# A change to a kernel

A Trainium2 kernel in Tile. Each change is traced through the code before it is run; then its result is given, and at the end why.

## The inputs

The reference program's inputs, by name, type and shape:

~~~text
L0_attn_x_seq: float32 [4, 1024, 128]
L0_attn_Wq: float32 [128, 128]
L0_attn_bq: float32 [128]
L0_attn_Wk: float32 [128, 128]
L0_attn_bk: float32 [128]
L0_attn_Wv: float32 [128, 128]
L0_attn_bv: float32 [128]
L0_attn_gamma: float32 []
L0_ffn_w_router: float32 [8, 128]
L0_ffn_w1: float32 [8, 128, 176]
L0_ffn_w2: float32 [8, 176, 128]
L0_ffn_w3: float32 [8, 128, 176]
L0_c: float32 [4, 128]
L0_wmod: float32 [128, 768]
L1_attn_Wq: float32 [4, 128, 128]
L1_attn_bq: float32 [4, 128]
L1_attn_Wk: float32 [4, 128, 128]
L1_attn_bk: float32 [4, 128]
L1_attn_Wv: float32 [4, 128, 128]
L1_attn_bv: float32 [4, 128]
L1_attn_Wo: float32 [4, 128, 128]
L1_attn_bo: float32 [4, 128]
L1_attn_W1: float32 [4, 128, 512]
L1_attn_b1: float32 [4, 512]
L1_attn_W2: float32 [4, 512, 128]
L1_attn_b2: float32 [4, 128]
L1_attn_g1: float32 [4, 128]
L1_attn_be1: float32 [4, 128]
L1_attn_g2: float32 [4, 128]
L1_attn_be2: float32 [4, 128]
L1_attn_gf: float32 [128]
L1_attn_bef: float32 [128]
L1_ffn_Wr: float32 [128, 8]
L1_ffn_br: float32 [8]
L1_ffn_W1: float32 [8, 128, 256]
L1_ffn_b1: float32 [8, 256]
L1_ffn_W2: float32 [8, 256, 128]
L1_ffn_b2: float32 [8, 128]
L1_c: float32 [4, 128]
L1_wmod: float32 [128, 768]
L2_attn_W_write: float32 [128, 128]
L2_attn_W_read: float32 [128, 128]
L2_attn_W_beta: float32 [1, 128]
L2_attn_decay: float32 [1]
L2_ffn_Wr: float32 [128, 8]
L2_ffn_br: float32 [8]
L2_ffn_W1: float32 [8, 128, 512]
L2_ffn_b1: float32 [8, 512]
L2_ffn_W2: float32 [8, 512, 128]
L2_ffn_b2: float32 [8, 128]
L2_c: float32 [4, 128]
L2_wmod: float32 [128, 768]
L3_attn_Wq: float32 [128, 128]
L3_attn_bq: float32 [128]
L3_attn_Wk: float32 [128, 128]
L3_attn_bk: float32 [128]
L3_attn_Wv: float32 [128, 128]
L3_attn_bv: float32 [128]
L3_attn_Wa: float32 [1, 128]
L3_attn_ba: float32 [1]
L3_attn_Wb: float32 [1, 128]
L3_attn_bb: float32 [1]
L3_attn_Wg: float32 [128, 128]
L3_attn_bg: float32 [128]
L3_attn_Wo: float32 [128, 128]
L3_attn_bo: float32 [128]
L3_ffn_Wp1: float32 [128, 128]
L3_ffn_bp1: float32 [128]
L3_ffn_Wp2: float32 [128, 8]
L3_ffn_bp2: float32 [8]
L3_ffn_W1: float32 [8, 128, 256]
L3_ffn_b1: float32 [8, 256]
L3_ffn_W2: float32 [8, 256, 128]
L3_ffn_b2: float32 [8, 128]
L3_ffn_Wo: float32 [128, 128]
L3_ffn_bo: float32 [128]
L3_c: float32 [4, 128]
L3_wmod: float32 [128, 768]
~~~

## The kernel

This version passes the check below. Parts that the changes do not touch are left out, as marked.

~~~python
from contextlib import ExitStack
import numpy as np
import concourse.bass as bass
import concourse.tile as tile
from concourse import mybir
from concourse._compat import with_exitstack
F32 = mybir.dt.float32
I32 = mybir.dt.int32
AF = mybir.ActivationFunctionType
ALU = mybir.AluOpType
AX = mybir.AxisListType
P = 128
B = 4
T = 1024
NS = T // P
NT = B * T
NC = NT // 512
NTL = NT // P
E = 8
L0H = 176
L0J = E * L0H // P
L1L = 4
BIG = 3.0e38
def _layout(spec):
    at, n = {}, 0
    for name, width in spec:
        at[name] = (n, n + width)
        n += width
    return at, n
_CONST, _CONST_N = _layout(
    [("ident", P), ("mu", P), ("sl", P), ("lvl", 7 * P), ("e_ji", P), ("e_ij", P), ("row1", P),
     ("n128", 1), ("p1", 1), ("pidx", 1), ("iota8", E), ("rank8", E),
     ("hm", 4), ("hsel", 16), ("bm", P), ("vm", 4 * P)]
)
_COLS_SPEC = [(f"c{i}", B) for i in range(4)] + [("l0_bq", 1), ("l0_bk", 1)]
# ... lines 36 to 40 left out
_COLS, _COLS_N = _layout(_COLS_SPEC)
_ROWS, _ROWS_N = _layout(
# ... lines 43 to 59 left out
def _constants():
    i = np.arange(P)
    out = np.zeros((P, _CONST_N), np.float32)
    def put(name, a):
        lo, hi = _CONST[name]
        out[:, lo:hi] = np.asarray(a, np.float32).reshape(P, hi - lo)
    row, col = i[:, None], i[None, :]
    put("ident", row == col)
    put("mu", row <= col)
    put("sl", col < row)
    lvl = []
    for k in range(7):
        s = 1 << k
        lvl.append((row // (2 * s) == col // (2 * s)) & ((row // s) % 2 == 1) & ((col // s) % 2 == 0))
    put("lvl", np.stack(lvl, 1))
    put("e_ji", np.maximum(col - row, 0))
# ... lines 76 to 88 left out
    def __init__(self, kind, tile_):
        self.kind, self.t, self.free_at = kind, tile_, 0.0
class Flow:
    LATENCY = 0.12
    TABLE = 1.3
    SLACK = 0.1
    def __init__(self):
        self.clock = dict.fromkeys(("PE", "DVE", "ACT", "POOL", "SP"), 0.0)
        self.free, self.marks, self.table = {}, {}, None
    def stock(self, kind, tiles):
        self.free[kind] = [Buf(kind, t) for t in tiles]
    def give(self, *bufs):
        for b in bufs:
            b.free_at = self.at
            self.free[b.kind].append(b)
    def mark(self, key, later=0.0):
        self.marks[key] = self.at + later
    def _start(self, chain):
        want = chain["want"]
        if want is None:
            return chain["t"]
        what, arg = want
        if what in ("rank", "spawn"):
            return chain["t"]
        if what == "run":
            table, arg = arg
            late = self.TABLE if table and table != self.table else 0.0
            return min(max(self.clock[e], chain["t"]) for e in arg) + late
        if what == "wait":
            return max(chain["t"], self.marks[arg]) if arg in self.marks else None
        kind, n = arg
        have = self.free[kind]
# ... lines 121 to 123 left out
    def run(self, chains):
        live = [{"gen": g, "t": 0.0, "want": None, "rank": 0.0, "no": i} for i, g in enumerate(chains)]
        while live:
            ready, asked = [], set()
            for c in sorted(live, key=lambda c: (c["rank"], c["no"])):
                if c["want"] is not None and c["want"][0] == "take":
                    kind = c["want"][1][0]
                    if kind in asked:
                        continue
                    asked.add(kind)
                s = self._start(c)
                if s is not None:
                    ready.append((s, c))
            assert ready, [c["want"] for c in live]
            first = min(s for s, _ in ready)
            at, c = next((s, c) for s, c in ready if s <= first + self.SLACK)
            got = None
            if c["want"] is None or c["want"][0] == "rank":
                self.at = c["t"]
            elif c["want"][0] == "spawn":
                self.at = c["t"]
                live.append({"gen": c["want"][1], "t": c["t"], "want": None, "rank": c["rank"], "no": c["no"]})
            elif c["want"][0] == "run":
                end = c["t"]
                table, costs = c["want"][1]
                if table and table != self.table:
                    self.table = table
                    self.clock["ACT"] += self.TABLE
                for e, cost in costs.items():
                    self.clock[e] = max(self.clock[e], c["t"]) + cost
                    end = max(end, self.clock[e])
                c["t"] = self.at = end + self.LATENCY
            elif c["want"][0] == "wait":
                c["t"] = self.at = at
            else:
                kind, n = c["want"][1]
                self.free[kind].sort(key=lambda b: b.free_at)
                got = [self.free[kind].pop(0) for _ in range(n)]
                c["t"] = self.at = at
            try:
                c["want"] = c["gen"].send(got)
                if c["want"][0] == "rank":
                    c["rank"] = c["want"][1]
            except StopIteration:
                live.remove(c)
def run(table=None, **engines):
    return ("run", (table, engines))
def take(kind, n=1):
    return ("take", (kind, n))
def one(kind):
    (b,) = yield take(kind)
    return b
def rank(r):
    return ("rank", r)
def spawn(chain):
    return ("spawn", chain)
def wait(key):
    return ("wait", key)
def mm_len(n, m=P):
    return max(n, m) * 0.00167 + 0.01
def dve_len(n):
    return 0.16 + 0.00104 * n
def act_len(n):
    return 0.25 + 0.00083 * n
def pool_len(n):
    return 0.2 + 0.0021 * n
TR_LEN = 0.11
@with_exitstack
def adaln_stack_kernel(ctx: ExitStack, tc: tile.TileContext, a):
    nc = tc.nc
    V, S, G, PE = nc.vector, nc.scalar, nc.gpsimd, nc.tensor
    cp = ctx.enter_context(tc.tile_pool(name="const", bufs=1))
    dram = ctx.enter_context(tc.tile_pool(name="dram", bufs=1, space=bass.MemoryType.DRAM))
    lnp = ctx.enter_context(tc.tile_pool(name="norm", bufs=2))
    sm = ctx.enter_context(tc.tile_pool(name="small", bufs=2))
    psp = ctx.enter_context(tc.tile_pool(name="psum", bufs=6, space=bass.MemoryType.PSUM))
    acp = ctx.enter_context(tc.tile_pool(name="pacc", bufs=2, space=bass.MemoryType.PSUM))
    uid = [0]
    wk = None
    def new(pool, shape, tag, dt=F32, **kw):
        uid[0] += 1
        return pool.tile(shape, dt, tag=tag, name=f"{tag}_{uid[0]}", **kw)
    def work(tag, shape=(P, 512), **kw):
        return new(wk, list(shape), tag, **kw)
    def norm_tile(tag):
        return new(lnp, [P, 512], tag)
    def once(tag, shape, **kw):
        return new(wk, list(shape), tag, bufs=1, **kw)
    def small(tag, shape):
        return new(sm, list(shape), tag)
    def ps(shape=(P, 512)):
        t = new(psp, [P, 512], "ps")
        n = int(np.prod(shape[1:]))
        v = t[: shape[0], :n]
        if len(shape) == 3:
            v = v.rearrange("p (a b) -> p a b", a=shape[1])
        return v
    def acc():
        return new(acp, [P, 512], "acc")
    def mm(out, lhsT, rhs, start=True, stop=True):
        PE.matmul(out, lhsT, rhs, start=start, stop=stop)
    def rep(ap, n):
        return ap.unsqueeze(1).to_broadcast([ap.shape[0], n, ap.shape[1]])
    def spread(ap, n):
        return ap.unsqueeze(2).to_broadcast([ap.shape[0], ap.shape[1], n])
    def v4(t):
        return t.rearrange("p (a b) -> p a b", b=P)
    x = cp.tile([P, NT], F32, name="x")
    h = cp.tile([P, NT], F32, name="h")
    cst = cp.tile([P, _CONST_N], F32, name="cst")
    cols = cp.tile([P, _COLS_N], F32, name="cols")
    rows = cp.tile([P, _ROWS_N], F32, name="rows")
# ... lines 236 to 238 left out
    def K(name):
        lo, hi = _CONST[name]
        return cst[:, lo:hi]
    def C(name, k=0):
        lo, _ = _COLS[name]
        return cols[:, lo + k : lo + k + 1]
    def R(name):
        lo, hi = _ROWS[name]
        return rows[:, lo:hi]
    ident, mu, sl = K("ident"), K("mu"), K("sl")
    ones = cp.tile([P, P], F32, name="ones")
    V.memset(ones, 1.0)
    mean_w = cp.tile([P, P], F32, name="mean_w")
    V.memset(mean_w, 1.0 / P)
    eps5 = cp.tile([P, 1], F32, name="eps5")
    V.memset(eps5, 1e-5)
    mhalf = cp.tile([P, 4], F32, name="mhalf")
    G.memset(mhalf, -0.5)
    def steps(t):
        return t.rearrange("p (b n i) -> p b n i", b=B, n=NS)
    x4, h4 = steps(x), steps(h)
    def chunk(t, c):
        return t[:, c * 512 : (c + 1) * 512]
# ... lines 262 to 264 left out
    def load_weights(i, pool):
        n = (_W0["w2"][1], _W1_N, _W2_N, _W3_N)[i]
        t = new(pool, [P, n], f"w{i}", bufs=1)
        for lo in range(0, n, 2048):
            hi = min(lo + 2048, n)
            nc.sync.dma_start(t[:, lo:hi], a[f"w{i}"][:, lo:hi])
        wts[i] = t
    def W(i, name, k=None, width=P):
        lo, hi = (_W0, _W1, _W2, _W3)[i][name]
        return wts[i][:, lo:hi] if k is None else wts[i][:, lo + k * width : lo + (k + 1) * width]
    late = ExitStack()
    late.__enter__()
    wp1 = late.enter_context(tc.tile_pool(name="weights1", bufs=1))
    early = ExitStack()
    early.__enter__()
    wp0 = early.enter_context(tc.tile_pool(name="weights0", bufs=1))
    load_weights(0, wp0)
    mods = []
    with tc.tile_pool(name="modp", bufs=2) as mp:
        for i in range(4):
# ... lines 285 to 292 left out
            md = cp.tile([P, 6, B], F32, name=f"mod{i}")
# ... lines 294 to 296 left out
            for k in (2, 5):
# ... lines 298 to 304 left out
                V.tensor_tensor(md[:, k, :], ng, sg, ALU.mult)
            mods.append(md)
    load_weights(1, wp1)
    load_weights(2, cp)
    load_weights(3, cp)
    def bcast(col4, tiles=4):
        out = ps((P, tiles, P))
        for t in range(tiles):
            mm(out[:, t, :], col4[:, t : t + 1].to_broadcast([P, P]), ident)
        return out
    def colsum(sq, weight):
        out = ps((P, 4))
        for t in range(4):
            mm(out[:, t : t + 1], sq[:, t, :], weight[:, 0:1])
        return out
    def layernorm(src, dst, affine):
# ... lines 321 to 328 left out
        S.activation(sd, var, AF.Sqrt, bias=eps5)
# ... lines 330 to 334 left out
        if len(affine) == 1:
            S.activation(dst, v4(xn), AF.Identity, scale=affine[0][0], bias=affine[0][1])
        else:
            for t in range(4):
                S.activation(
                    dst[:, t, :], xn[:, t * P : (t + 1) * P], AF.Identity, scale=affine[t][0], bias=affine[t][1]
                )
    def mod_col(i, k, b):
        return mods[i][:, k, b : b + 1]
    def ln_step(i, n):
        layernorm(x4[:, :, n, :], h4[:, :, n, :], [(mod_col(i, 1, b), mod_col(i, 0, b)) for b in range(B)])
    def ln_chunk(i, c):
        b = c // 2
        layernorm(v4(chunk(x, c)), v4(chunk(h, c)), [(mod_col(i, 4, b), mod_col(i, 3, b))])
    def add_gated_step(i, n, val):
        for b in range(B):
            V.scalar_tensor_tensor(x4[:, b, n, :], val[:, b, :], mod_col(i, 2, b), x4[:, b, n, :], ALU.mult, ALU.add)
    def add_gated_chunk(i, c, val):
        V.scalar_tensor_tensor(chunk(x, c), val, mod_col(i, 5, c // 2), chunk(x, c), ALU.mult, ALU.add)
    def gather(idx, table, width, tag):
# ... lines 355 to 359 left out
        for b in range(B):
# ... lines 361 to 363 left out
            )
            out.append(w)
        return out
    def flow():
        return Flow()
    def banks():
        return [ps() for _ in range(6)] + [acc() for _ in range(2)]
    def stock(fl, kind, n, shape=(P, B, P), dt=F32):
        fl.stock(kind, [new(wk, list(shape), f"{kind}{i}", bufs=1, dt=dt) for i in range(n)])
    def norm_stock(fl, n):
        fl.stock("xt", [v4(norm_tile(("ln_xc", "ln_sq", "ln_xn")[i % 3])) for i in range(n)])
        for kind, shape in (("st", (P, 4, 6)), ("mv", (P, 4, 2)), ("ve", (P, 4)), ("rs", (P, 4))):
            stock(fl, kind, 2, shape)
    def flat(t):
        return t.rearrange("p a b -> p (a b)")
    def norm(fl, src, dst, affine):
# ... lines 380 to 382 left out
        yield run(PE=4 * TR_LEN)
# ... lines 384 to 386 left out
        yield run(ACT=act_len(512))
        S.copy(xt, p)
        fl.give(pb)
        st, mv = (yield from one("st")), (yield from one("mv"))
        ve, rs = (yield from one("ve")), (yield from one("rs"))
        yield run(DVE=4 * dve_len(P) + 5 * 0.16)
# ... lines 393 to 397 left out
        yield run(POOL=1.0)
        G.tensor_tensor(rs.t, ve.t, mhalf, ALU.pow)
        yield run(DVE=4 * dve_len(P))
# ... lines 401 to 407 left out
        yield run(PE=4 * TR_LEN)
# ... lines 409 to 411 left out
        if len(affine) == 1:
            yield run(ACT=act_len(512) + 0.1)
            S.activation(dst, p, AF.Identity, scale=affine[0][0], bias=affine[0][1])
        else:
            yield run(ACT=4 * act_len(P) + 0.4)
            for t in range(4):
                S.activation(dst[:, t, :], p[:, t, :], AF.Identity, scale=affine[t][0], bias=affine[t][1])
        fl.give(pb)
    def first_max(v, m, oh, r):
        n = v.shape[1]
        V.tensor_reduce(m, v, AX.X, ALU.max)
        V.tensor_tensor(oh, v, spread(m, E), ALU.is_equal)
        V.tensor_tensor(oh, oh, rep(K("rank8"), n), ALU.mult)
        V.tensor_reduce(r, oh, AX.X, ALU.max)
        V.tensor_tensor(oh, oh, spread(r, E), ALU.is_equal)
    def route_stock(fl):
        stock(fl, "rt", 2, (P, 4, B * E))
        stock(fl, "rm", 2, (P, 3, B))
        stock(fl, "gt", 2, (E, 512))
        fl.stock("gd", [dram.tile([E, 512], F32, name=f"gd{uid[0]}_{i}") for i in range(3)])
        uid[0] += 1
    def normalise(p, s):
        V.tensor_reduce(s, p, AX.X, ALU.add)
        V.reciprocal(s, s)
        V.tensor_tensor(p, p, spread(s, E), ALU.mult)
    def route(fl, n, wr, bias):
# ... lines 438 to 442 left out
        yield run(PE=4 * mm_len(E))
        for b in range(B):
            mm(lg[:, b, :], h4[:, b, n, :], wr)
        yield run(DVE=0.5)
        if bias is not None:
            V.tensor_tensor(p, lg, rep(bias, B), ALU.add)
            lg = p
        V.tensor_reduce(m, lg, AX.X, ALU.max)
        V.tensor_tensor(p if bias is None else rest, lg, spread(m, E), ALU.subtract)
        fl.give(pb)
        if bias is None:
            yield run("exp", ACT=0.3)
            S.activation(p, p, AF.Exp)
# ... lines 456 to 462 left out
            V.tensor_tensor(p, p, oh1, ALU.mult)
        else:
            ex = yield from one("ex")
            yield run("exp", ACT=0.3)
# ... lines 467 to 477 left out
        yield run(PE=4 * TR_LEN)
# ... lines 479 to 481 left out
        yield run(ACT=act_len(512))
        S.copy(gt.t, pb.t[:E, :])
        fl.give(pb)
        yield run(SP=0.2)
# ... lines 486 to 488 left out
    def l0():
# ... lines 490 to 509 left out
        V.tensor_copy(dw, pw[:, P - 1 : P])
        V.tensor_tensor(pw[:, :P], pw[:, :P], mu, ALU.mult)
        dec, grow, g128 = pw[:, :P], pw[:, P : 2 * P], pw[:, 2 * P :]
        fl = flow()
        psum = banks()
        fl.stock("ps", psum[:7])
        fl.stock("po", psum[7:])
        norm_stock(fl, 3)
        route_stock(fl)
        fl.stock("o", [v4(norm_tile(tag)) for tag in ("ln_xc", "ln_sq", "ln_xn")])
        for kind, n in (("q", 2), ("k", 1), ("kd", 2), ("at", 2), ("qs", 2)):
            stock(fl, kind, n)
        stock(fl, "va", 2, (P, B, P + 1))
# ... lines 523 to 529 left out
        def affine(k):
            return [(mod_col(0, k + 1, b), mod_col(0, k, b)) for b in range(B)]
        def prep(w):
            for n in range(w, NS, 2):
                yield rank(n - 2)
                yield from norm(fl, x4[:, :, n, :], h4[:, :, n, :], affine(0))
                yield from prep_step(n)
        def prep_step(n):
# ... lines 538 to 546 left out
            va, kd = (yield from one("va")), (yield from one("kd"))
            pv, pk = yield take("ps", 2)
            yield run(PE=4 * mm_len(P) + 4 * TR_LEN)
            for b in range(B):
# ... lines 551 to 553 left out
            yield run(DVE=dve_len(512), ACT=act_len(512))
            V.tensor_tensor(va.t[:, :, :P], v4(pv.t), rep(R("l0_bv"), B), ALU.add)
            S.activation(kd.t, v4(pk.t), AF.Copy, scale=dw)
            fl.give(pv, pk)
            at = yield from one("at")
            pb = yield from one("ps")
            yield run(PE=4 * mm_len(P))
            for b in range(B):
                mm(v4(pb.t)[:, b, :], kb.t[:, b, :], qb.t[:, b, :])
            yield run(DVE=dve_len(512))
            V.tensor_tensor(at.t, v4(pb.t), rep(dec, B), ALU.mult)
            fl.give(pb, kb)
            qs = None
            if n:
                qs = yield from one("qs")
                yield run(POOL=pool_len(512))
                G.tensor_tensor(qs.t, qb.t, rep(grow, B), ALU.mult)
            fl.give(qb)
            ready[n] = va, kd, at, qs
            fl.mark(("prep", n))
        def halves_of(pbs):
            return [pb.t[:, : 2 * (P + 1)].rearrange("p (a b) -> p a b", a=2) for pb in pbs]
        def state():
            for n in range(NS - 1):
                yield rank(n - 2)
                yield wait(("prep", n))
                va, kd, _, _ = ready[n]
                s = yield from one("s")
                pbs = yield take("ps", 2)
                yield run(PE=4 * mm_len(P + 1))
                for b in range(B):
                    mm(halves_of(pbs)[b // 2][:, b % 2, :], kd.t[:, b, :], va.t[:, b, :])
                yield run(DVE=2 * dve_len(2 * P + 2))
                for i, p in enumerate(halves_of(pbs)):
                    b2 = slice(2 * i, 2 * i + 2)
                    if n:
                        V.scalar_tensor_tensor(s.t[:, b2, :], states[n - 1].t[:, b2, :], g128, p, ALU.mult, ALU.add)
                    else:
                        V.tensor_copy(s.t[:, b2, :], p)
                fl.give(*pbs)
                states[n] = s
                fl.mark(("s", n))
        def attn():
            for n in range(NS):
                yield rank(n - 1)
                yield wait(("prep", n))
                va, kd, at, qs = ready.pop(n)
                if n:
                    yield wait(("s", n - 1))
                s = states[n - 1]
                o = yield from one("o")
                pbs = yield take("ps", 2)
                yield run(PE=(8 if n else 4) * mm_len(P + 1))
                for b in range(B):
                    p = halves_of(pbs)[b // 2][:, b % 2, :]
                    mm(p, at.t[:, b, :], va.t[:, b, :], True, n == 0)
                    if n:
                        mm(p, qs.t[:, b, :], s.t[:, b, :], False, True)
                rds = yield take("rd", 2)
                yield run(DVE=0.7)
                for rd, p in zip(rds, halves_of(pbs)):
                    V.tensor_scalar(rd.t, p[:, :, P], 1e-6, None, ALU.add)
                    V.reciprocal(rd.t, rd.t)
                yield run(ACT=4 * act_len(P))
                for b in range(B):
                    p = halves_of(pbs)[b // 2][:, b % 2, :P]
                    S.activation(o.t[:, b, :], p, AF.Copy, scale=rds[b // 2].t[:, b % 2 : b % 2 + 1])
                fl.give(*pbs, *rds, at)
                if n:
                    fl.give(qs)
                if n < NS - 1:
                    yield wait(("s", n))
                fl.give(va, kd)
                if n:
                    fl.give(s)
                pb = yield from one("ps")
                yield run(PE=4 * TR_LEN)
                for b in range(B):
                    PE.transpose(v4(pb.t)[:, b, :], o.t[:, b, :], ident)
                fl.give(o)
                yield run(DVE=4 * dve_len(P))
                add_gated_step(0, n, v4(pb.t))
                fl.give(pb)
                fl.mark(("x", n))
        def router():
            for n in range(NS):
                yield rank(n)
                yield wait(("x", n))
                yield from norm(fl, x4[:, :, n, :], h4[:, :, n, :], affine(3))
                gt, gd = yield from route(fl, n, W(0, "wr"), None)
                fl.give(gt)
                routed[n] = gd
                fl.mark(("routed", n))
        def gate_loads():
            for n in range(NS):
                yield rank(n)
                yield wait(("gates", n))
                yield wait(("routed", n))
                gd = routed.pop(n)
                for j in range(L0J):
                    g = yield from one("gate")
                    lo = j * P
                    cuts = [lo] + [e * L0H for e in range(E + 1) if lo < e * L0H < lo + P] + [lo + P]
                    yield run(SP=0.2 * len(cuts))
                    for c0, c1 in zip(cuts, cuts[1:]):
                        e = c0 // L0H
                        nc.sync.dma_start(g.t[c0 - lo : c1 - lo, :], gd.t[e, :].partition_broadcast(c1 - c0))
                    gates[n, j] = g
                    fl.mark(("gate", n, j), 3.0)
                fl.give(gd)
        def experts(w, ways):
            for i in range(w, NS * L0J, ways):
                n, j = divmod(i, L0J)
                yield rank(n + 4 + j / L0J)
                yield wait(("gate", n, j))
                hn = h4[:, :, n, :]
                u = yield from one("fu")
                pa, pb = yield take("ps", 2)
                yield run(PE=2 * mm_len(512))
                mm(v4(pa.t), W(0, "w1", j), hn)
                mm(v4(pb.t), W(0, "w3", j), hn)
                yield run("silu", ACT=act_len(512))
                S.activation(u.t, pa.t, AF.Silu)
                yield run(DVE=dve_len(512))
                V.tensor_tensor(u.t, u.t, pb.t, ALU.mult)
                fl.give(pa, pb)
                g = gates.pop((n, j))
                yield run(POOL=pool_len(512))
                G.tensor_tensor(u.t, u.t, g.t, ALU.mult)
                fl.give(g)
                if n not in pos:
                    pos[n] = None
                    pos[n] = [(yield from one("po")), 0]
                    fl.mark(("po", n))
                yield wait(("po", n))
                yield run(PE=mm_len(512))
                po, k = pos[n]
                mm(po.t, W(0, "w2", j), u.t, k == 0, k == L0J - 1)
                pos[n][1] += 1
                fl.give(u)
                if k == L0J - 1:
                    yield run(DVE=4 * dve_len(P))
                    for b in range(B):
                        V.scalar_tensor_tensor(
                            x4[:, b, n, :], v4(po.t)[:, b, :], mod_col(0, 5, b), x4[:, b, n, :], ALU.mult, ALU.add
                        )
                    fl.give(po)
        fl.run([state(), attn(), prep(0), prep(1), router(), gate_loads()] + [experts(w, 4) for w in range(4)])
    def l1_attn():
        y4 = h4
        fl = flow()
        for kind, n in (("q", 3), ("k", 3), ("kt", 2), ("v", 2), ("rb", 2), ("fe", 2), ("tmp", 2), ("rde", 1),
                        ("at", 8), ("y1", 2), ("fu", 3)):
            stock(fl, kind, n)
        psum = banks()
        fl.stock("ps", psum[:3])
        fl.stock("acc", psum[3:4])
        fl.stock("sp", psum[4:])
        norm_stock(fl, 3)
        fl.stock("z", [v4(norm_tile(tag)) for tag in ("ln_xc", "ln_sq", "ln_xn")])
        stock(fl, "qx", 2, (P, 4, B, P))
        stock(fl, "vz", 2, (P, B, 544))
        stock(fl, "rd", 2, (P, B, 16))
        for b in fl.free["vz"]:
            G.memset(b.t, 0.0)
        kv, ks = once("kv", (P, B, P)), once("ks", (P, B))
        ahead, behind = -3, 1
        def first():
            for n in range(NS):
                yield rank(n + ahead)
                yield from norm(fl, x4[:, :, n, :], y4[:, :, n, :], [(mod_col(1, 1, b), mod_col(1, 0, b)) for b in range(B)])
                fl.mark(("y", 0, n))
        def prep(which):
            for l in range(L1L):
                for n in range(which, NS, 2):
                    yield rank(l * NS + n + ahead)
                    yield wait(("y", l, n))
                    yield from prep_step(l, n)
        def prep_step(l, n):
            yn = y4[:, :, n, :]
            qb, kb = (yield from one("q")), (yield from one("k"))
            es = yield take("fe", 2)
            for e, o, nm in zip(es, (qb, kb), "qk"):
                pb = yield from one("ps")
                yield run(PE=mm_len(512))
                mm(v4(pb.t), W(1, "w" + nm, l), yn)
                yield run(DVE=dve_len(512), ACT=act_len(512))
                V.tensor_scalar(flat(e.t), pb.t, C(f"l1_b{nm}{l}"), 0.0, ALU.add, ALU.min)
                S.activation(flat(o.t), pb.t, AF.Relu, bias=C(f"l1_b{nm}{l}"))
                fl.give(pb)
            vb = yield from one("v")
            vp = yield from one("ps")
            yield run(PE=4 * mm_len(P))
            for b in range(B):
                mm(v4(vp.t)[:, b, :], y4[:, b, n, :], W(1, "wv", l))
            yield run("exp", ACT=2 * act_len(512))
            for e in es:
                S.activation(e.t, e.t, AF.Exp)
            yield run(POOL=2 * pool_len(512))
            for e, o in zip(es, (qb, kb)):
                G.tensor_tensor(o.t, o.t, e.t, ALU.add)
            fl.give(*es)
            q, k = qb.t, kb.t
            lo = _ROWS["l1_bv"][0] + l * P
            yield run(DVE=dve_len(512))
            V.tensor_tensor(vb.t, v4(vp.t), rep(rows[:, lo : lo + P], B), ALU.add)
            fl.give(vp)
            kt = yield from one("kt")
            kp = yield from one("ps")
            yield run(PE=4 * TR_LEN)
            for b in range(B):
                PE.transpose(v4(kp.t)[:, b, :], k[:, b, :], ident)
            yield run(ACT=act_len(512))
            S.copy(kt.t, v4(kp.t))
            fl.give(kp)
            if n or l:
                yield wait(("ks", l, n - 1) if n else ("ks", l - 1, NS - 1))
            qc = yield from one("tmp")
            cb = yield from one("ps")
            cum = v4(cb.t)
            yield run(PE=4 * mm_len(P))
            for b in range(B):
                mm(cum[:, b, :], kt.t[:, b, :], mu)
            if n:
                yield run(DVE=4 * dve_len(P) + 0.15)
                for b in range(B):
                    V.scalar_tensor_tensor(
                        qc.t[:, b, :], cum[:, b, :], ks[:, b : b + 1], q[:, b, :], ALU.add, ALU.mult
                    )
                V.tensor_tensor(ks, ks, cum[:, :, P - 1], ALU.add)
            else:
                yield run(DVE=dve_len(512) + 0.15)
                V.tensor_tensor(qc.t, cum, q, ALU.mult)
                V.tensor_copy(ks, cum[:, :, P - 1])
            fl.mark(("ks", l, n))
            fl.give(cb)
            rd = yield from one("rd")
            db = yield from one("ps")
            den = db.t[:, : B * 16].rearrange("p (a b) -> p a b", a=B)
            yield run(PE=4 * mm_len(16))
            for b in range(B):
                mm(den[:, b, :], qc.t[:, b, :], K("hsel"))
            fl.give(qc)
            yield run(DVE=0.8)
            V.tensor_scalar(rd.t, den, 1e-6, None, ALU.add)
            V.reciprocal(rd.t, rd.t)
            fl.give(db)
            rde = yield from one("rde")
            yield run(POOL=0.6)
            G.tensor_copy(rde.t.rearrange("p b (h e) -> p (b h) e", e=8), spread(rd.t.rearrange("p b h -> p (b h)"), 8))
            fl.give(rd)
            rb = yield from one("rb")
            rp = yield from one("ps")
            yield run(PE=4 * TR_LEN)
            for b in range(B):
                PE.transpose(v4(rp.t)[:, b, :], rde.t[:, b, :], ident)
            fl.give(rde)
            yield run(ACT=act_len(512))
            S.copy(rb.t, v4(rp.t))
            fl.give(rp)
            qx, vz = (yield from one("qx")), (yield from one("vz"))
            yield run(ACT=4 * act_len(512), POOL=4 * 0.45)
            for s in range(4):
                S.activation(qx.t[:, s, :, :], q, AF.Copy, scale=K("hm")[:, s : s + 1])
            for b in range(B):
                to = vz.t[:, b, :].rearrange("p (j r) -> p j r", r=136)[:, :, :P]
                G.tensor_copy(
                    to.rearrange("p j (g s) -> p j g s", s=32)[:, :, :, :8],
                    vb.t[:, b, :].rearrange("p (g j e) -> p j g e", g=4, j=4),
                )
            ready[l, n] = (qb, kb, kt, vb, rb, qx, vz)
            fl.mark(("prep", l, n))
        ready = {}
        ats, nums = {}, {}
        every = [(l, n) for l in range(L1L) for n in range(NS)]
        def scores():
            for l, n in every:
                yield rank(l * NS + n)
                yield wait(("prep", l, n))
                k, qx = ready[l, n][1].t, ready[l, n][5].t
                for b in range(B):
                    sps = yield take("sp", 4)
                    yield run(PE=mm_len(512) + 0.2)
                    for d in (2, 3, 1, 0):
                        g = slice(32 * d, 32 * d + 32)
                        mm(v4(sps[d].t), k[g, b, :], qx[g, :, b, :])
                    ats[l, n, b] = [sps, None, None]
                    fl.mark(("scores", l, n, b))
        def mask_dve():
            for l, n in every:
                yield rank(l * NS + n)
                for b in range(B):
                    yield wait(("scores", l, n, b))
                    sps = ats[l, n, b][0]
                    at3 = yield take("at", 3)
                    yield run(DVE=3 * dve_len(512))
                    for d in range(3):
                        V.tensor_tensor(at3[d].t, v4(sps[d].t), rep(mu, 4), ALU.mult)
                    fl.give(*sps[:3])
                    ats[l, n, b][1] = at3
                    fl.mark(("dve", l, n, b))
        def mask_act():
            for l, n in every:
                yield rank(l * NS + n)
                for b in range(B):
                    yield wait(("scores", l, n, b))
                    sp = ats[l, n, b][0][3]
                    a = yield from one("at")
                    yield run(ACT=act_len(512))
                    S.copy(a.t, v4(sp.t))
                    fl.give(sp)
                    yield run(POOL=pool_len(512))
                    G.tensor_tensor(a.t, a.t, rep(mu, 4), ALU.mult)
                    ats[l, n, b][2] = a
                    fl.mark(("act", l, n, b))
        def state():
            for l, n in every:
                yield rank(l * NS + n)
                yield wait(("prep", l, n))
                _, _, kt, vb, _, _, _ = ready[l, n]
                if n < NS - 1:
                    if n:
                        t = yield from one("tmp")
                    kp = yield from one("ps")
                    yield run(PE=4 * mm_len(P))
                    for b in range(B):
                        mm(v4(kp.t)[:, b, :], kt.t[:, b, :], vb.t[:, b, :])
                    if n:
                        yield run(DVE=dve_len(512))
                        V.tensor_tensor(t.t, v4(kp.t), rep(K("bm"), B), ALU.mult)
                        fl.give(kp)
                        yield wait(("inter", l, n))
                        yield run(POOL=pool_len(512))
                        G.tensor_tensor(kv, kv, t.t, ALU.add)
                        fl.give(t)
                    else:
                        if l:
                            yield wait(("inter", l - 1, NS - 1))
                        yield run(DVE=dve_len(512))
                        V.tensor_tensor(kv, v4(kp.t), rep(K("bm"), B), ALU.mult)
                        fl.give(kp)
                fl.give(kt, vb)
                fl.mark(("kv", l, n))
        def values():
            for l, n in every:
                yield rank(l * NS + n)
                nb = yield from one("acc")
                num = v4(nb.t)
                yield wait(("prep", l, n))
                if n:
                    yield wait(("kv", l, n - 1))
                    q = ready[l, n][0].t
                    yield run(PE=4 * mm_len(P))
                    for b in range(B):
                        PE.matmul(
                            num[:, b, :], kv[:, b, :], q[:, b, :], start=b == 0, stop=False, skip_group_check=True
                        )
                    fl.mark(("inter", l, n))
                for b in range(B):
                    yield wait(("dve", l, n, b))
                    yield wait(("act", l, n, b))
                    _, at3, a = ats.pop((l, n, b))
                    at4 = at3 + [a]
                    vz = ready[l, n][6].t
                    yield run(PE=4 * mm_len(P) + 0.3)
                    for s in range(4):
                        for d in (3, 2, 1, 0):
                            g = slice(32 * d, 32 * d + 32)
                            PE.matmul(
                                num[g, b, :], vz[:, b, s * P + 32 * d : s * P + 32 * d + 32], at4[d].t[:, s, :],
                                start=n == 0 and s == 0 and b == 0, stop=s == 3, skip_group_check=True,
                            )
                    fl.give(*at4)
                nums[l, n] = nb
                fl.mark(("num", l, n))
        def attn_out():
            for l, n in every:
                yield rank(l * NS + n)
                yield wait(("num", l, n))
                nb = nums.pop((l, n))
                qb, kb, kt, vb, rb, qx, vz = ready.pop((l, n))
                at = yield from one("tmp")
                yield run(DVE=dve_len(512))
                V.tensor_tensor(at.t, v4(nb.t), rb.t, ALU.mult)
                fl.give(nb, qb, kb, rb, qx, vz)
                z = yield from one("z")
                pb = yield from one("ps")
                yield run(PE=mm_len(512))
                mm(v4(pb.t), W(1, "wo", l), at.t)
                fl.give(at)
                yield run(DVE=dve_len(512))
                V.scalar_tensor_tensor(z.t, v4(pb.t), C(f"l1_bo{l}"), y4[:, :, n, :], ALU.add, ALU.add)
                fl.give(pb)
                ready["z", l, n] = z
                fl.mark(("z", l, n))
        def tail(which):
            for l in range(L1L):
                for n in range(which, NS, 2):
                    yield rank(l * NS + n + behind)
                    yield wait(("z", l, n))
                    yield from tail_step(l, n, ready.pop(("z", l, n)))
        def tail_step(l, n, z):
            y1 = yield from one("y1")
            yield from norm(fl, z.t, y1.t, [(C(f"l1_g1{l}"), C(f"l1_be1{l}"))])
            fl.give(z)
            po = yield from one("ps")
            for f in range(4):
                u = yield from one("fu")
                pb = yield from one("ps")
                yield run(PE=mm_len(512))
                mm(pb.t, W(1, "w1", 4 * l + f), flat(y1.t))
                yield run("gelu", ACT=act_len(512))
                S.activation(flat(u.t), pb.t, AF.Gelu, bias=C(f"l1_b1{l}", f))
                fl.give(pb)
                yield run(PE=mm_len(512))
                mm(po.t, W(1, "w2", 4 * l + f), flat(u.t), f == 0, f == 3)
                fl.give(u)
            yield run(DVE=dve_len(512))
            V.scalar_tensor_tensor(flat(y1.t), po.t, C(f"l1_b2{l}"), flat(y1.t), ALU.add, ALU.add)
            fl.give(po)
            yn = y4[:, :, n, :]
            yield from norm(fl, y1.t, yn, [(C(f"l1_g2{l}"), C(f"l1_be2{l}"))])
            fl.give(y1)
            fl.mark(("y", l + 1, n))
            if l == L1L - 1:
                o = yield from one("y1")
                yield from norm(fl, yn, o.t, [(C("l1_gf"), C("l1_bef"))])
                yield run(DVE=4 * dve_len(P))
                add_gated_step(1, n, o.t)
                fl.give(o)
        chains = [attn_out(), state(), values(), mask_dve(), mask_act(), scores()]
        fl.run(chains + [tail(0), tail(1), prep(0), prep(1), first()])
    def l1_ffn():
        fl = flow()
        psum = banks()
        fl.stock("ps", psum[:6])
        fl.stock("po", psum[6:])
        norm_stock(fl, 3)
        route_stock(fl)
        stock(fl, "ex", 2, (P, B, E))
        stock(fl, "fu", 6, (P, 512))
        stock(fl, "gate", 12, (P, 512))
        routed, gates, pos = {}, {}, {}
        def router():
            for n in range(NS):
                yield rank(n - 1)
# ... lines 1000 to 1009 left out
        def gate_loads():
            for n in range(NS):
                yield rank(n)
                yield wait(("gates", n))
                yield wait(("routed", n))
                gd = routed.pop(n)
                for e in range(E):
                    g = yield from one("gate")
# ... lines 1018 to 1022 left out
        def experts(w, ways):
            for i in range(w, NS * E, ways):
# ... lines 1025 to 1027 left out
                hn = h4[:, :, n, :]
                g = gates.pop((n, e))
                us = yield take("fu", 2)
                for j, u in enumerate(us):
                    pa = yield from one("ps")
# ... lines 1033 to 1055 left out
    def tri_inverse(fl, key, cl, w):
        lvl, lv = K("lvl"), {}
        def masks():
            for k in range(7):
                b = yield from one(f"lv{w}")
                yield run(POOL=pool_len(512))
                G.tensor_tensor(b.t, cl.t, rep(lvl[:, k * P : (k + 1) * P], B), ALU.mult)
                lv[k] = b
                fl.mark((key, k))
            fl.give(cl)
# ... lines 1066 to 1069 left out
        yield run(PE=4 * TR_LEN)
        for b in range(B):
            PE.transpose(v4(pb.t)[:, b, :], lv[0].t[:, b, :], ident)
        yield run(DVE=dve_len(512))
        V.tensor_tensor(ub.t, rep(ident, B), v4(pb.t), ALU.subtract)
        fl.give(lv[0], pb)
        for k in range(1, 7):
            yield wait((key, k))
            tb, db = (yield from one("iT")), (yield from one("iD"))
            pd, pt = yield take("ps", 2)
            yield run(PE=4 * mm_len(P) + 4 * TR_LEN)
            for b in range(B):
# ... lines 1082 to 1084 left out
            yield run(ACT=2 * act_len(512))
            S.copy(db.t, v4(pd.t))
            S.copy(tb.t, v4(pt.t))
            fl.give(pd, pt, lv[k])
            nb = yield from one("iU")
# ... lines 1090 to 1098 left out
    def log_sigmoid(out, v, tag):
        n = v.shape[1]
        t = small(tag + "t", (P, n))
        V.tensor_scalar(t, v, -1.0, None, ALU.mult)
        V.tensor_tensor(t, t, v, ALU.min)
        S.activation(t, t, AF.Exp)
        S.activation(t, t, AF.Ln, bias=ones[:, 0:1])
        V.scalar_tensor_tensor(out, v, 0.0, t, ALU.min, ALU.subtract)
    def delta_stock(fl, ways):
        fl.stock("ps", banks())
        norm_stock(fl, 3)
        for kind, n in (("iU", 2 * ways + 1), ("iT", ways), ("iD", ways), ("cl", ways)):
            stock(fl, kind, n)
        for w in range(ways):
            stock(fl, f"lv{w}", 2)
        stock(fl, "rn", ways, (P, 4))
        stock(fl, "ns", 2, (P, 4))
    def unit_keys(fl, src, kt, kf):
        pb = yield from one("ps")
        yield run(PE=4 * TR_LEN)
        for b in range(B):
            PE.transpose(v4(pb.t)[:, b, :], src[:, b, :], ident)
        yield run(ACT=act_len(512))
        S.copy(kt, v4(pb.t))
        fl.give(pb)
        st, mv = (yield from one("st")), (yield from one("mv"))
        ns, rn = (yield from one("ns")), (yield from one("rn"))
        yield run(DVE=4 * dve_len(P) + 7 * 0.16)
# ... lines 1127 to 1133 left out
        yield run(POOL=1.0)
        G.tensor_tensor(rn.t, ns.t, mhalf, ALU.pow)
        yield run(DVE=4 * dve_len(P))
# ... lines 1137 to 1140 left out
        yield run(PE=4 * TR_LEN)
        for b in range(B):
            PE.transpose(v4(pb.t)[:, b, :], kt[:, b, :], ident)
        yield run(ACT=act_len(512))
        S.copy(kf, v4(pb.t))
        fl.give(pb)
    def add_gated(fl, i, n, val):
        yield run(DVE=4 * dve_len(P))
        add_gated_step(i, n, val)
    def norms(fl, i, early, w):
        for n in range(w, NS, 2):
            yield rank(n - early)
            affine = [(mod_col(i, 1, b), mod_col(i, 0, b)) for b in range(B)]
            yield from norm(fl, x4[:, :, n, :], h4[:, :, n, :], affine)
            fl.mark(("h", n))
    def l2_attn():
# ... lines 1157 to 1161 left out
        S.activation(up, K("e_ji"), AF.Exp, scale=lg)
        V.tensor_tensor(up, up, mu, ALU.mult)
        de_row = once("l2_der", (P, P))
        S.activation(de_row, K("row1"), AF.Exp, scale=lg)
# ... lines 1166 to 1171 left out
        fl = flow()
# ... lines 1173 to 1179 left out
        def prep(w):
            for n in range(w, NS, ways):
                yield rank(n - 2)
                yield wait(("h", n))
                yield from prep_step(n, w)
        def prep_step(n, w):
# ... lines 1186 to 1209 left out
            for b in range(B):
                V.scalar_tensor_tensor(cl.t[:, b, :], gm[:, b, :], be.t[:, b : b + 1], lo, ALU.mult, ALU.mult)
            V.tensor_tensor(am.t, gm, rep(up, B), ALU.mult)
            fl.give(pb)
            kbd, kdw, kde = (yield from one("kbd")), (yield from one("kdw")), (yield from one("kde"))
            def side():
# ... lines 1216 to 1224 left out
                if n:
                    G.tensor_tensor(kde.t, kf.t, rep(de_row, B), ALU.mult)
                fl.give(kt, kf)
                fl.mark(("side", n))
# ... lines 1229 to 1246 left out
        def state():
            for n in range(NS):
# ... lines 1249 to 1270 left out
                if n < NS - 1:
# ... lines 1272 to 1277 left out
                    if n:
                        V.scalar_tensor_tensor(s.t, states[n - 1].t, ctd, v4(pb.t), ALU.mult, ALU.add)
                    else:
                        V.tensor_copy(s.t, v4(pb.t))
                    fl.give(pb)
# ... lines 1283 to 1285 left out
        def out():
            for n in range(NS):
                yield rank(n - 1)
                yield wait(("vn", n))
                _, _, am, _, _, kde = ready.pop(n)
                vn, s = news.pop(n), states[n - 1]
                o, o2 = (yield from one("o")), (yield from one("o2"))
                pb = yield from one("ps")
                yield run(PE=(8 if n else 4) * mm_len(P))
                for b in range(B):
                    mm(v4(pb.t)[:, b, :], vn.t[:, b, :], am.t[:, b, :], True, n == 0)
                    if n:
                        mm(v4(pb.t)[:, b, :], s.t[:, b, :], kde.t[:, b, :], False, True)
                yield run(ACT=act_len(512))
                S.copy(o.t, v4(pb.t))
                fl.give(pb, vn, am, kde)
                pb = yield from one("ps")
# ... lines 1303 to 1313 left out
    def pick(lg, tag):
        oh = once(tag + "oh", (P, B, E))
        first_max(lg, small(tag + "m", (P, B)), oh, small(tag + "r", (P, B)))
        V.tensor_tensor(oh, oh, rep(K("iota8"), B), ALU.mult)
        i = small(tag + "i", (P, B))
        V.tensor_reduce(i, oh, AX.X, ALU.add)
        return i
    def l2_ffn():
# ... lines 1322 to 1329 left out
        lg = small("pk", (P, B, E))
        V.tensor_tensor(lg, p, rep(R("l2f_br"), B), ALU.add)
        ws = gather(pick(lg, "pk"), a["g2"], G2_N, "g2")
        for c in range(NC):
# ... lines 1334 to 1344 left out
    def l3_attn():
        z4 = steps(once("z", (P, NT)))
        ways = 3
        fl = flow()
# ... lines 1349 to 1358 left out
        def gates():
            for n in range(NS):
                yield rank(n - 9)
                yield wait(("h", n))
                pb = yield from one("ps")
                yield run(PE=mm_len(512))
                mm(v4(pb.t), W(3, "wg"), h4[:, :, n, :])
                yield run("sigmoid", ACT=act_len(512))
                S.activation(z4[:, :, n, :], v4(pb.t), AF.Sigmoid, bias=C("l3_bg"))
                fl.give(pb)
                fl.mark(("z", n))
        def prep(w):
            for n in range(w, NS, ways):
                yield rank(n - 2)
                yield wait(("h", n))
                yield from prep_step(n, w)
        def prep_step(n, w):
# ... lines 1376 to 1388 left out
            for half in range(2):
# ... lines 1390 to 1395 left out
                b2 = slice(2 * half, 2 * half + 2)
                V.tensor_tensor(vb.t[:, b2, :], p[:, :, :P], rep(R("l3_bv"), 2), ALU.add)
                V.tensor_tensor(abt[:, b2, :], p[:, :, P:], rep(R("l3_bab"), 2), ALU.add)
                fl.give(pb)
            yield wait(("z", NS - 1))
# ... lines 1401 to 1413 left out
            yield run(PE=mm_len(4))
            mm(pb.t[:, :B], mu, la.t)
            yield run(DVE=0.18)
            V.tensor_copy(cum.t, pb.t[:, :B])
# ... lines 1418 to 1438 left out
            yield run(ACT=act_len(512))
            S.copy(lo.t, v4(pb.t))
            fl.give(pb)
            cl = yield from one("cl")
# ... lines 1443 to 1453 left out
            def side():
# ... lines 1455 to 1458 left out
                if n < NS - 1:
                    for b in range(B):
                        G.tensor_scalar(kdw.t[:, b, :], kt.t[:, b, :], up.t[:, b, P - 1 : P], None, ALU.mult)
                G.tensor_tensor(up.t, up.t, rep(mu, B), ALU.mult)
                if n:
                    for b in range(B):
# ... lines 1465 to 1489 left out
        def state():
            for n in range(NS):
# ... lines 1492 to 1513 left out
                if n < NS - 1:
# ... lines 1515 to 1520 left out
                    if n:
                        for b in range(B):
# ... lines 1523 to 1525 left out
                            )
                    else:
                        V.tensor_copy(r.t, v4(pb.t))
                    fl.give(pb)
# ... lines 1530 to 1534 left out
                if n < NS - 1:
# ... lines 1536 to 1540 left out
                    yield run(ACT=act_len(512))
                    S.copy(s.t, v4(pb.t))
                    fl.give(pb)
                    states[n] = s
                fl.mark(("s", n))
        def out():
            for n in range(NS):
                yield rank(n - 1)
                yield wait(("un", n))
                un, ut = news.pop(n)
                pb = yield from one("ps")
                yield run(PE=4 * TR_LEN)
                for b in range(B):
                    PE.transpose(v4(pb.t)[:, b, :], un.t[:, b, :], ident)
                yield run(ACT=act_len(512))
                S.copy(ut.t, v4(pb.t))
                fl.give(pb)
                yield wait(("r", n))
                fl.give(un)
                _, _, _, _, kt, up, crow, qb = ready.pop(n)
                o, o2 = (yield from one("o")), (yield from one("o2"))
                pb = yield from one("ps")
# ... lines 1563 to 1573 left out
                pb = yield from one("ps")
                yield run(PE=(8 if n else 4) * mm_len(P))
                for b in range(B):
                    mm(v4(pb.t)[:, b, :], kt.t[:, b, :], up.t[:, b, :], True, n == 0)
# ... lines 1578 to 1593 left out
    def l3_ffn():
# ... lines 1595 to 1599 left out
        S.activation(hid, p, AF.Gelu, bias=C("l3_fbp1"))
# ... lines 1601 to 1603 left out
        lg = small("pk", (P, B, E))
        V.tensor_tensor(lg, p, rep(R("l3f_bp2"), B), ALU.add)
        m = small("pkm", (P, B))
        V.tensor_reduce(m, lg, AX.X, ALU.max)
# ... lines 1608 to 1635 left out
    for i, half in enumerate([l0, l1_attn, l1_ffn, l2_attn, l2_ffn, l3_attn, l3_ffn]):
        if half is l1_attn:
            early.close()
        if half is l2_attn:
            late.close()
        with tc.tile_pool(name=f"half{i}", bufs=2) as wk:
            half()
def _packed(inputs):
    d = {k: np.asarray(v) for k, v in inputs.items()}
    f = np.float32
    def pack(at, n, parts):
        out = np.zeros((P, n), f)
        for name, v in parts.items():
            lo, hi = at[name]
            v = np.asarray(v)
            v = v.reshape(v.shape[0], -1)
            out[: v.shape[0], lo:hi] = v
        return out
    def by_rows(w):
        return w.reshape(-1, P, w.shape[-1]).transpose(1, 0, 2)
# ... lines 1656 to 1674 left out
    }
    out["rows"] = np.concatenate([rows[k].reshape(-1) for k in _ROWS]).astype(f, copy=False)
    for i in range(4):
        out[f"wmod{i}"] = np.ascontiguousarray(d[f"L{i}_wmod"])
# ... lines 1679 to 1701 left out
    def table(pre):
        w1, w2 = d[pre + "W1"], d[pre + "W2"]
        nf = w1.shape[2] // P
        return np.concatenate([
            w1, w2.reshape(E, nf, P, P).transpose(0, 2, 1, 3).reshape(E, P, nf * P),
            d[pre + "b1"].reshape(E, nf, P).transpose(0, 2, 1), d[pre + "b2"].reshape(E, P, 1),
        ], 2).reshape(E * P, -1)
# ... lines 1709 to 1711 left out
def kernel(**inputs):
# ... lines 1713 to 1718 left out
    aps = {
        k: nc.dram_tensor(f"in_{k}", v.shape, _mybir.dt.from_np(v.dtype), kind="ExternalInput").ap()
        for k, v in arrays.items()
    }
    aps["out"] = nc.dram_tensor("out_x", (P, NT), F32, kind="ExternalOutput").ap()
# ... lines 1724 to 1728 left out
~~~

## The check

Each version is built for the chip and then run in the instruction-level simulator with its race detector on. The run must end, and the outputs must be finite and agree with the reference within bounds. A version can fail by a data race, a semaphore race, a deadlock, NaN or inf, wrong values, a read of memory that it has not written, or a refusal by the build. The simulator fills memory that was never written with NaN and refuses most reads of bytes that still belong to an earlier tile. Tile gives a tile its slot at its first write; tiles of one tag take their slots in the order in which the code first writes them, while other ready work may be reordered; a deadlock over slots is found when the kernel is built.

## Change 1, to the kernel above

~~~diff
--- before.py
+++ after.py
@@ -708,7 +708,7 @@
         psum = banks()
         fl.stock("ps", psum[:3])
         fl.stock("acc", psum[3:4])
-        fl.stock("sp", psum[4:])
+        fl.stock("sp", [psum[4:]])
         norm_stock(fl, 3)
         fl.stock("z", [v4(norm_tile(tag)) for tag in ("ln_xc", "ln_sq", "ln_xn")])
         stock(fl, "qx", 2, (P, 4, B, P))
@@ -832,24 +832,32 @@
                 yield wait(("prep", l, n))
                 k, qx = ready[l, n][1].t, ready[l, n][5].t
                 for b in range(B):
-                    sps = yield take("sp", 4)
-                    yield run(PE=mm_len(512) + 0.2)
+                    quad = yield from one("sp")
+                    yield run(PE=mm_len(512) + 0.3)
+                    mm(v4(quad.t[3])[:, 0, 0:1], k[:32, b, :], qx[:32, 0, b, 0:1])
                     for d in (2, 3, 1, 0):
                         g = slice(32 * d, 32 * d + 32)
-                        mm(v4(sps[d].t), k[g, b, :], qx[g, :, b, :])
-                    ats[l, n, b] = [sps, None, None]
+                        mm(v4(quad.t[d]), k[g, b, :], qx[g, :, b, :])
+                    ats[l, n, b] = [quad, None, None]
                     fl.mark(("scores", l, n, b))
+        def through(quad):
+            if quad in half_read:
+                half_read.remove(quad)
+                fl.give(quad)
+            else:
+                half_read.append(quad)
+        half_read = []
         def mask_dve():
             for l, n in every:
                 yield rank(l * NS + n)
                 for b in range(B):
                     yield wait(("scores", l, n, b))
-                    sps = ats[l, n, b][0]
+                    quad = ats[l, n, b][0]
                     at3 = yield take("at", 3)
                     yield run(DVE=3 * dve_len(512))
                     for d in range(3):
-                        V.tensor_tensor(at3[d].t, v4(sps[d].t), rep(mu, 4), ALU.mult)
-                    fl.give(*sps[:3])
+                        V.tensor_tensor(at3[d].t, v4(quad.t[d]), rep(mu, 4), ALU.mult)
+                    through(quad)
                     ats[l, n, b][1] = at3
                     fl.mark(("dve", l, n, b))
         def mask_act():
@@ -857,11 +865,11 @@
                 yield rank(l * NS + n)
                 for b in range(B):
                     yield wait(("scores", l, n, b))
-                    sp = ats[l, n, b][0][3]
+                    quad = ats[l, n, b][0]
                     a = yield from one("at")
                     yield run(ACT=act_len(512))
-                    S.copy(a.t, v4(sp.t))
-                    fl.give(sp)
+                    S.copy(a.t, v4(quad.t[3]))
+                    through(quad)
                     yield run(POOL=pool_len(512))
                     G.tensor_tensor(a.t, a.t, rep(mu, 4), ALU.mult)
                     ats[l, n, b][2] = a
~~~

### Trace

1. Hunks in order.
- `fl.stock("sp", [psum[4:]])`: kind "sp" becomes one Buf whose `.t` is a list of four PSUM tiles, not four Bufs.
- `scores()`: `take("sp", 4)` becomes `one("sp")`; the PE cost rises by 0.1; one extra matmul writes column 0 of `quad.t[3]`; the four score matmuls index `quad.t[d]`; `ats` stores `quad`.
- New `through(quad)` and list `half_read`.
- `mask_dve()`: reads `quad.t[0..2]`; `fl.give(*sps[:3])` becomes `through(quad)`.
- `mask_act()`: reads `quad.t[3]`; `fl.give(sp)` becomes `through(quad)`.

2. Stock and slots. `banks()` returns six "ps" tiles and two "acc" tiles. `psum[4:]` is ps4, ps5, acc0, acc1. `stock` builds `[Buf(kind, t) for t in tiles]`, giving one Buf with `t = [ps4, ps5, acc0, acc1]`. So `quad.t[3]` is acc1, always. Earlier the index-to-bank mapping followed the `free_at` sort; now it is fixed. Eight tiles remain on `bufs=6` plus `bufs=2`, so PSUM use is unchanged. `yield from one("sp")` asks `("take", ("sp", 1))` and pops one Buf. The tail of `_start` is left out; the printed part passes `kind, n` as for every other `one`.

3. Does the order of first writes cause a slot deadlock? At (l,n,b) = (0,0,0) the order is acc1 (extra matmul), acc0 (d=2), acc1, ps5, ps4. Tag "acc" has two tiles in `l1_attn` and two slots; tag "ps" has six and six. Each tile needs only a slot released by `l0`, whose instructions are all traced earlier and depend on nothing in `l1_attn`. acc1 taking its slot before acc0 leaves one slot for acc0, so no cycle forms.

4. Host bookkeeping of `through`. `half_read = []` is assigned after the `def`, but before `fl.run(...)`, and generators start only inside `run`. The visible `Buf.__init__` sets `kind`, `t`, `free_at`; only one "sp" Buf exists, so `quad in half_read` matches exactly when the list is non-empty.
- Trip (0,0,0): `scores` takes quad, marks. Whichever mask chain is first appends it; the second removes it and calls `fl.give(quad)`. The list is empty again.
- Trip (0,0,1): `scores` blocks until that give, then repeats.
- Middle trip (2,3,1) and last trip (3,7,3): identical, as each mask chain calls `through` once per (l,n,b), 4·8·4 = 128 times each, 128 gives for 128 takes.
Could one chain call twice before the other calls once? Its second call sits behind `wait(("scores", l, n, b))` for the next b, which needs the give. That wait closes it.

5. Does a bank get rewritten in trace order before it is read? In `mask_dve` the three `V.tensor_tensor(at3[d].t, v4(quad.t[d]), ...)` precede `through(quad)`; in `mask_act`, `S.copy(a.t, v4(quad.t[3]))` precedes it. The give happens on the second call, after all four reads are traced. Tile then records the next trip's matmuls as write-after-read on each tile and emits the waits.

6. Removed gives and Flow deadlock. The old `take("sp", 4)` needed three Bufs from `mask_dve` and one from `mask_act`; the new take needs both `through` calls, the same condition. "at" has 8 Bufs, 4 per trip. With trip i holding 4 until `values` runs `fl.give(*at4)`, trip i+1 takes 3+1 = 4. Neither mask chain can reach trip i+2 before both have read trip i+1, the stock keeps at most 8 held, and the marks ("dve") and ("act") that `values` waits for before it frees trip i come without further takes. `ats[l, n, b][0]` is read before those marks, so `ats.pop` cannot precede it.

7. Legality of the extra matmul. `v4(quad.t[3])` is [128,4,128]; `[:, 0, 0:1]` is [128,1], fp32 PSUM, partition 0, byte 0 of the bank. Stationary `k[:32, b, :]` is [32,128]; moving `qx[:32, 0, b, 0:1]` is [32,1]. K = 32 on both, M = 128 matches the output partitions, N = 1. Both operands start at SBUF partition 0, row tile 0, as the d=0 matmul does. A one-column fp32 output has the same form as `colsum`'s `out[:, t : t + 1]`, and its 4-byte dtype and alignment meet the PSUM write rule.

8. Who writes its inputs? `kb.t` is written by `S.activation(flat(o.t), pb.t, AF.Relu, ...)` and the Pool add; `qx.t[:, s, :, :]` by the four scaled copies, all 128 partitions, before `fl.mark(("prep", l, n))`, on which `scores` waits. Element (0..31, s=0, b, 0) lies inside that write.

9. Does the extra value survive? `mm` defaults to `start=True, stop=True`, a closed group. The d=3 matmul also has `start=True` and covers 128 partitions × 512 columns of acc1. The Trainium skill, "PSUM — Partial Sum Buffer", says such a matmul clears the bank's written-bits on the quadrants it writes and overwrites its output, and that matmuls start and complete in program order. Column 0 therefore ends as the d=3 score, and `S.copy` reads correct data.

10. The main suspicion: two row tiles writing one bank. PE sequence per trip:
- extra: row tile 0 → acc1
- d=2: row tile 64 → acc0
- d=3: row tile 96 → acc1
- d=1: row tile 32 → ps5
- d=0: row tile 0 → ps4

The extra matmul and d=3 come from different row tiles and both write acc1, all four quadrants, column 0 in common. In the passing loop each row tile has its own bank. Does queue order separate them? The Trainium skill, "TensorE: Matmul & The Clock Gate", states that matmuls on distinct row groups run concurrently, starting about 4 ns apart; program order fixes start and end order, not non-overlap. The PSUM page adds that different row tiles may not access one bank at the same time, that software must synchronise them, and that a clash raises an error or gives silently wrong sums at one or two columns. The d=2 matmul in between is on a third row group and another bank, so it runs alongside both and is no fence.

11. Does any wait fall between them? Tile gives two TensorE instructions on one tile queue order only, not a semaphore. The waits for the previous `S.copy` of acc1 attach to the extra matmul, ahead of both. d=2 waits for the earlier DVE read of acc0, which says nothing about the extra matmul finishing, and on trip (0,0,0) no read from `l1_attn` exists to wait on. d=3 reads `k[96:128]` and `qx[96:128]`, produced by Pool and ACT, again unrelated to PE completion. No printed line orders the completion of the extra write before the start of d=3.

12. Remaining neighbours. The matmul before the extra one is either the prior trip's d=0 (row tile 0, ps4) or another chain's matmul on "ps" or "acc" kind tiles ps0–ps3: different banks. The prior trip's d=3 write to acc1 is separated from the extra matmul through `S.copy`, which waits for d=3 and is waited on in turn.

13. Weighing. Bookkeeping, slots, operand legality and values all close. The open fault is the unordered pair of step 10: row tiles 0 and 96 writing acc1, present on all 128 trips and first met at (0,0,0). Values would come out right in issue order, so the expected report is a PSUM bank conflict from the race check. A builder refusal of the same pair is the lesser possibility. The forecast is a data race.

Verdict before the run: it fails with a data race (chance of passing: 36 in 100).

### Result

The version failed with a data race.

~~~text
PsumBankConflict: PSUM bank conflict (core 0): PE WRITE(acc_150_2185) and the earlier PE WRITE(acc_150_2185) both use PSUM bank 6, partitions 0-31, and nothing orders them: the earlier instruction is PE instruction #790 and engine PE is only synchronized with PE instructions through #787. PSUM collision: two Tensor Engine matmuls from different row tiles (stationary operands at SBUF partitions 0 and 96, tiling mode 32x128) write the same PSUM bank quadrant (partitions 0-127 and 0-127) without ordering. The PE array runs different row tiles of one tiling mode concurrently; on trn2 this is NRT error 1004 (PSUM_COLLISION) at 4 or more fp32 columns per matmul and silently wrong sums at 1-2 columns.
Prior Instruction I-2444 :  PE Matmult out=[dt.float32@acc_150_2185_set:[[512, 128], [1, 1]]] in=[dt.float32@qx0_165_2200_set+128:[[2048, 32], [1, 1]], dt.float32@k0_116_2151_set+128:[[512, 32], [1, 128]]] start_tensor_calc=True stop_tensor_calc=True tile_size=(32, 128) tile_position=(0, 0) 
Current Instruction I-2446 :  PE Matmult out=[dt.float32@acc_150_2185_set:[[512, 128], [1, 512]]] in=[dt.float32@qx0_165_2200_set+196736:[[2048, 32], [512, 4], [1, 128]], dt.float32@k0_116_2151_set+49280:[[512, 32], [1, 128]]] start_tensor_calc=True stop_tensor_calc=True tile_size=(32, 128) tile_position=(96, 0)  update:S[PE_49]++1
~~~

## Trying a fix

Steps 10 and 11 found it: I-2444 is the extra matmul, stationary at partition 0, I-2446 the `d == 3` matmul at 96, both writing `acc_150_2185`, bank 6. A repair must put both on one row tile; operands from partition 96 keep the early touch of `quad.t[3]`.

~~~diff
--- before.py
+++ after.py
@@ -835,5 +835,5 @@
                     quad = yield from one("sp")
                     yield run(PE=mm_len(512) + 0.3)
-                    mm(v4(quad.t[3])[:, 0, 0:1], k[:32, b, :], qx[:32, 0, b, 0:1])
+                    mm(v4(quad.t[3])[:, 0, 0:1], k[96:, b, :], qx[96:, 0, b, 0:1])
                     for d in (2, 3, 1, 0):
                         g = slice(32 * d, 32 * d + 32)
~~~

Both writers of `quad.t[3]` now use row tile 96, where queue order is enough, while `d == 2` between them keeps its own bank. The new operands are [32, 128] and [32, 1], a part of what the `d == 3` matmul already reads, so no bytes or banks are added. The later matmul starts a fresh group and overwrites column 0. The remaining risk is a fault in the one-Buf bookkeeping or slots that this message hid, which steps 3 to 6 make small. Chance of passing: 92 in 100.

The patched version passed the check.

The run confirms that two writes to `quad.t[3]` from row tile 96 pass, in the simulator and not on a chip. This cures the fault, adds no wait and keeps the early touch. "A repair must put both on one row tile" is too strong: a wait on the extra matmul's completion would order them too. The bookkeeping of `through` ran in the passing version, but no run tested it alone.

## Why change 1 failed

The deciding rule stands in the message and in the Trainium skill, "PSUM — Partial Sum Buffer": different row tiles of one tiling mode must not write one bank and quadrant unless software orders them. Before the change each row tile had its own `sps[d]`, and every rewrite waited on that bank's reader.

A chip is exposed too. Skill and message agree on error 1004 from 4 columns and silently wrong sums at 1–2; this 1-against-512 pair was not run on a chip.

The trace in hindsight. Step 10 decided it, with step 11 showing that no wait separates the pair.

Step 13's "first met at (0,0,0)" is not borne out: both reported instructions carry offset 128 within the row, so b = 1. The message does not say why b = 0 went unreported. Step 13's "present on all 128 trips" is not borne out either: the b = 0 trip before it wrote the same banks and drew no report, so step 11's finding of no wait is confirmed only for the reported trip.

Step 9's "`S.copy` reads correct data" rested on issue order, which step 10 shows does not keep row tiles apart. The patched version did run to its end with correct values, with both writes on row tile 96.

The first result settles step 13's lesser doubt: the build accepted the pair, and the one-column output of step 7. Step 2 leaned on the left-out tail of `_start`. The trace named no second fault, and the patched version showed none.

To carry over. When a change adds a matmul whose operands span only some of the 128 partitions into a PSUM bank, list the operands' start partition for every matmul that writes that bank before the next wait on PE completion. Two different row tiles of one tiling mode there conflict despite queue order where their outputs share a 32-partition quadrant, even with a matmul to another bank between them.
